# A change to a kernel

A Trainium2 kernel in raw Bass. Each change is traced through the code before it is run; then its result is given, and at the end why.

## The inputs

The reference program's inputs, by name, type and shape:

~~~text
x: float32 [8, 512, 512]
itok_B_0_15: int32 [8]
itok_B_34_63: int32 [8]
fside_Bx16xSxS_0: float32 [8, 16, 512, 512]
itok_B_0_7: int32 [8]
condB_dt: float32 [8]
mask_Bx1xSxS_bk0: bool [8, 1, 512, 512]
L0_cond_down_W: float32 [128, 512]
L0_cond_down_b: float32 [128]
L0_cond_up_W: float32 [512, 128]
L0_cond_up_b: float32 [512]
L0_cond_expert_W: float32 [16, 128, 128]
L0_cond_expert_b: float32 [16, 128]
L0_cond_domain_emb: float32 [16, 128]
L0_cond_ln_gamma: float32 [512]
L0_cond_ln_beta: float32 [512]
L1_cond_W_ada: float32 [512, 1024]
L1_cond_b_ada: float32 [1024]
L1_cond_Wq: float32 [512, 512]
L1_cond_bq: float32 [512]
L1_cond_Wk: float32 [512, 512]
L1_cond_bk: float32 [512]
L1_cond_Wv: float32 [512, 512]
L1_cond_bv: float32 [512]
L1_cond_Wo: float32 [512, 512]
L1_cond_bo: float32 [512]
L1_cond_W1: float32 [512, 2048]
L1_cond_b1: float32 [2048]
L1_cond_W2: float32 [2048, 512]
L1_cond_b2: float32 [512]
L1_cond_g2: float32 [512]
L1_cond_beta2: float32 [512]
L2_cond_Wi: float32 [8, 512, 2048]
L2_cond_bi: float32 [8, 2048]
L2_cond_Wo: float32 [8, 2048, 512]
L2_cond_bo: float32 [8, 512]
L2_cond_gamma: float32 [8, 512]
L2_cond_beta: float32 [8, 512]
L3_cond_A_grid: float32 [2, 512, 512]
L3_cond_B_grid: float32 [3, 512, 512]
~~~

## The kernel

This version passes the check below. Parts that the changes do not touch are left out, as marked.

~~~python
import math
from contextlib import ExitStack
import numpy as np
import concourse.bass as bass
from concourse import mybir
ALU = mybir.AluOpType
ACT = mybir.ActivationFunctionType
F32 = mybir.dt.float32
F16 = mybir.dt.float16
BF16 = mybir.dt.bfloat16
I32 = mybir.dt.int32
U8 = mybir.dt.uint8
LINKS_A = 18
LINKS_B = 134
P = 128
B, S, D = 8, 512, 512
T = S // P
C = D // P
NE0, A = 16, 128
H, HD = 16, 32
G = H // 4
FF = 2048
NF = FF // P
NE2 = 8
WS = 256.0
# ... lines 26 to 30 left out
    def __init__(self, order, unsignalled=(), preceding=None):
        self.uses = [0] * 8
        self.place = {}
        last = {bank: key for key, bank in preceding or order}
        self.first, seen = {}, set()
        for key, bank in order:
# ... lines 37 to 52 left out
HT = H * T
NQ = G * T
SLOTS_ALL = NQ + 4
# ... lines 56 to 66 stand in the diff
DVE_L0 = {5: (("stats0", 0), ("stats0", 1)), 6: (("stats0", 2), ("stats0", 3)),
          10: (("stats1", 0), ("stats1", 1)), 11: (("stats1", 2), ("stats1", 3))}
POOL_L0 = {2: (("up_bias",),), 9: (("rstd", 0),), 10: (("gain0", 0), ("gain0", 1)), 11: (("gain0", 2), ("gain0", 3)),
           14: (("rstd", 1),)}
OF_THIS = ("q", "k", "v", "R")
def attention_slots(final):
    order, ring = [], 0
    for u in range(SLOTS_ALL):
        if u < NQ:
            order += [(("S", u, i), i) for i in range(4)]
        for v, kb in pv_parts(u):
            if v % 2 == 0 and kb == 0:
                order.append((("ctx", v // 2), 7))
        keys = [("T", u - 2, 3)] if 1 < u <= NQ + 1 else []
        keys += [key for key in BESIDE.get(u, []) if not final or key[0] in OF_THIS] + ([("T", u - 1, i) for i in range(3)] if 0 < u <= NQ else [])
        for key in keys:
            order.append((key, 4 + ring % 3))
# ... lines 84 to 89 stand in the diff
    w2 = [(a["W2"][k * P:(k + 2) * P, :].rearrange("(k p) n -> p k n", p=P), k) for k in range(0, NF, 2)]
    return w1[:C] + w2[:2] + w1[C:C + 2] + w2[2:3] + w1[C + 2:] + w2[3:]
def staged(stage, late, i, at):
    v = stage[:, i, :] if i < C else late[:, i - C, :] if i < NS else stage[:, i - NS + 2, :]
    return v if isinstance(at, tuple) else v.rearrange("p (k n) -> p k n", k=2)
def staged_in(stage_in, i):
# ... lines 96 to 102 left out
def attention_order(final):
    order = [(("q", 0), 4), (("k", 0), 5), (("v", 0), 6), (("v", 1), 7)]
# ... lines 105 to 107 left out
def is_final(it):
    return isinstance(it, int)
def attention_pass(nc, a, ada_rows, x2_dram, sh):
    stage, late, stage_in, cols, cols_in = sh["stage"], sh["late"], sh["stage_in"], sh["cols"], sh["cols_in"]
    x1T, x1T_split, w_hi, w_split, x2_out = sh["hT"], sh["hT_split"], sh["w_hi"], sh["w_split"], sh["x2_out"]
    banks = Banks(attention_order(False), ("ctx",))
    banks_final = Banks(attention_order(True), ("ctx",), attention_order(False))
    with ExitStack() as ctx:
        def sb(name, shape, dt):
            return ctx.enter_context(nc.sbuf_tensor(name, shape, dt))
        def sem(name):
            return ctx.enter_context(nc.semaphore(name))
# ... lines 120 to 123 left out
        ident = sb("ident", [P, P], F32)
# ... lines 125 to 140 left out
        xT = [sb(f"xT_{h}", [P, C, S], F16) for h in ("hi", "lo")]
# ... lines 142 to 149 left out
        tiles = sh["w1_words"][:, 0:4 * NR, :]
# ... lines 151 to 158 left out
        hT = [ctx32[:, h * D // 2:(h + 1) * D // 2].bitcast(F16) for h in range(2)]
# ... lines 160 to 174 left out
        mv = sb("mv", [P, T, 2], F32)
        var = sb("var", [P, T], F32)
# ... lines 177 to 183 stand in the diff
        vec_later_in = sem("vec_later_in")
        dom_in = sem("dom_in")
# ... lines 186 to 213 left out
        g_split = sem("g_split")
# ... lines 215 to 236 left out
        carrier = sem("wait_carrier")
# ... lines 238 to 255 left out
        def claim(pe, it, key):
            bank, _, last = place(it, key)
            signal, per, k = read_by(last)
            if last[0] == "S":
                k += last[1] * T
            if last[0] == "T":
                k += last[1] * T // 2
            first = (banks_final if is_final(it) else banks).first[key]
            pe.wait_ge(signal, base.get(signal, 0) + it * per + (0 if first else k + 1))
            return psum[bank]
        def arrived(eng, it, key):
            bank, before, _ = place(it, key)
            eng.wait_ge(full[bank], it * banks.uses[bank] + before + 1)
            return psum[bank]
        def full_of(it, key):
            return full[place(it, key)[0]]
        def beside(it, u):
            return [key for key in BESIDE.get(u, []) if not is_final(it) or key[0] in OF_THIS]
        FIRST = [("xT", c) for c in range(C)] + [("down",), ("expert",)] + [("up", t) for t in range(T)]
        FIRST += [("x1T", c) for c in range(C)]
        FIRST_BANK = {key: i if i < 6 else i - 6 for i, key in enumerate(FIRST)}
# ... lines 277 to 407 left out
                l0_tile(pool, it, ("xT", C - 1))
# ... lines 409 to 453 left out
        def _(pe):
            begin(pe, "tensor")
            pe.wait_ge(ident_set, 3)
            def three(out, w, x, first, last):
                pe.matmul(out, w[0], x[0], start=first, stop=False)
                pe.matmul(out, w[0], x[1], start=False, stop=False)
                return pe.matmul(out, w[1], x[0], start=False, stop=last)
# ... lines 461 to 517 left out
            def sequence(it):
# ... lines 519 to 562 left out
                def values(v, kb):
# ... lines 564 to 571 left out
                    for i in range(4):
                        h = 4 * g + i
                        mm = pe.matmul(psum[7][HD * i:HD * i + HD, cols], v32[:, kb, h * HD:(h + 1) * HD],
# ... lines 575 to 577 left out
                def turn(u, i):
                    pe.wait_ge(prob_ready, 1 + it * HT + 4 * u + i + 1)
                    bank = claim(pe, it, ("T", u, i))
                    for t in range(T):
                        mm = pe.transpose(bank[:, t * P:(t + 1) * P], tiles[:, 4 * (u % NR) + i, t * P:(t + 1) * P],
                                          ident[:, :])
                    mm.then_inc(full_of(it, ("T", u, i)), 1)
                def out_products(c):
# ... lines 586 to 588 left out
                    for t in range(T):
                        if c == 0:
                            claim(pe, it, ("wo", t))
                        mm = three(psum[t][:, :], [x[:, c, t * P:(t + 1) * P] for x in xT],
# ... lines 593 to 618 left out
                        turn(u - 1, 2)
                for c in range(C):
# ... lines 621 to 626 stand in the diff
        @block.scalar
        def _(act):
            begin(act, "scalar")
            def l0_part(it, key):
                q = before_it(it)
                if key[0] == "xT":
                    bank = l0_tile(act, it, key)
                    act.activation(xT[0][:, key[1], :], bank[:, :], ACT.Copy).then_inc(x_hi, 1)
                if key[0] == "x1T":
                    bank = l0_tile(act, it, key)
                    act.activation(x1T[0][:, key[1], :], bank[:, :], ACT.Copy).then_inc(x1_hi, 1)
# ... lines 638 to 641 left out
                if key[0] == "expert":
                    act.wait_ge(expert_ready, q + 1)
                    act.wait_ge(g_split, q + 1)
# ... lines 645 to 678 left out
            def sequence(it):
                def take(key):
# ... lines 681 to 688 left out
                    elif name == "R":
# ... lines 690 to 693 left out
                        act.activation(rinv_T[:, :], bank[:, :], ACT.Copy).then_inc(rinv_T_ready, 1)
# ... lines 695 to 699 left out
                def context_hi(g):
                    act.wait_ge(ctx_ready, 1 + it * G + g + 1)
                    act.activation(xT[0][:, g, :], ctx32[:, :], ACT.Identity, bias=bv[:, g:g + 1]).then_inc(ctx_hi, 1)
                def evacuate(u, i):
                    bank = arrived(act, it, ("T", u, i))
                    act.wait_ge(pv_done, 1 + it * (NQ // 2) + max(0, u // 2 - 1))
                    act.activation(pT[:, (u // 2) % 2, i, :, (u % 2) * P:(u % 2 + 1) * P],
                                   bank[:, :].rearrange("p (t q) -> p t q", t=T), ACT.Copy).then_inc(pT_ready[1], 1)
                for u in range(SLOTS_ALL):
# ... lines 709 to 716 stand in the diff
                            h, j = 4 * (u // T) + i, u % T
                            act.wait_ge(scored, 1 + it * HT + 4 * u + i + 1)
# ... lines 719 to 807 left out
                    bank = l0_tile(dve, it, ("up", i))
# ... lines 809 to 954 left out
                        dve.scalar_tensor_tensor(out=sh["w1"][1][:, i, 0:2 * D], in0=stage[:, i, :], scalar=WS,
                                                 in1=sh["w1"][0][:, i, 0:2 * D], op0=ALU.mult, op1=ALU.subtract).then_inc(w_split, 1)
# ... lines 957 to 965 left out
STEPS = 2 * NF
LAG_DOWN = 2
NW = 6
# ... lines 969 to 972 left out
CHUNK = {k: (4 + 2 * k if k < NW else NF + k - 3) for k in range(NF)}
LAST_POOL = 3 + 14
KEPT = 4
NORM2 = 2 * NF - 9
def ffn_pass(nc, a, x2_dram, out, sh):
    stage, late, stage_in, cols, cols_in = sh["stage"], sh["late"], sh["stage_in"], sh["cols"], sh["cols_in"]
    w1, xT, w_hi, w_split = sh["w1"], sh["hT"], sh["w_hi"], sh["w_split"]
    order, ring = [], 0
    def in_ring(key):
        nonlocal ring
        order.append((key, 4 + ring % 4))
# ... lines 984 to 997 stand in the diff
            return ctx.enter_context(nc.sbuf_tensor(name, shape, dt))
        def sem(name):
            return ctx.enter_context(nc.semaphore(name))
        w2 = [sb(f"w2_{h}", [P, NF, D], F16) for h in ("hi", "lo")]
        wl = [sb(f"wl_{h}", [P, NW, 2 * D], F16) for h in ("hi", "lo")]
        raw = stage[:, 0:2, :]
        prod = stage[:, 2:4, :].rearrange("p n (h d) -> p (n h) d", h=2)
        tmp, outt = (stage[:, i, :].rearrange("p (h d) -> p h d", h=2) for i in (4, 5))
        x2_first = stage[:, C:C + 2, :].rearrange("p n (h d) -> p (n h) d", h=2)
        ident = sb("ident2", [P, P], F32)
        dmat = sb("dmat", [P, 10, P], F16)
        bi = sb("bi", [P, NF], F32)
        g2, beta2, b2, b1, dt, idx = (cols[n] for n in ("g2", "beta2", "b2", "b1", "dt", "idx"))
# ... lines 1011 to 1016 stand in the diff
        grid = sb("grid", [P, 3, D], F32)
        halo_w = sb("halo_w", [8, P], F16)
        halo = sb("halo", [8, T, D], F16)
        vsp, msp = ([late[:, i + j, :].bitcast(F16).rearrange("p (t d) -> p t d", t=T) for j in range(2)] for i in (4, 6))
        edge = sb("edge", [P, 4], F32)
        last_grid = [w.rearrange("p c f -> p (c f)").bitcast(F32).rearrange("p (h t d) -> p h t d", h=2, t=T)[:, half, :, :]
                     for w in (w1[0][:, :, :], w1[1][:, :, :]) for half in range(2)] + [prod[:, :, :]]
        last_prod = [w[:, :, :].rearrange("p k d -> p (k d)").bitcast(F32) for w in w2]
        last_ghost = sb("last_ghost", [P, 6], F32)
        half_id, minus_half_id, minus_id = (x2[:, 0, i * P:(i + 1) * P] for i in range(3))
        stats = sb("stats2", [P, T, 6], F32)
        mv = sb("mv2", [P, T, 2], F32)
# ... lines 1029 to 1041 stand in the diff
        chunk_hi = sem("chunk_hi")
        chunk_split = sem("chunk_split")
# ... lines 1044 to 1051 stand in the diff
        acc_full = sem("acc_full")
        x3_ready = sem("x3_ready")
        x3b_ready = sem("x3b_ready")
        r_ready = sem("r_ready")
        x2b_ready = sem("x2b_ready")
        h2_ready = sem("h2_ready")
# ... lines 1058 to 1063 left out
        y_done = sem("y_part_done")
# ... lines 1065 to 1079 left out
        carrier = sem("ffn_wait_carrier")
# ... lines 1081 to 1084 left out
        def begin(eng, name):
            for s in BEGUN[name]:
                eng.sem_inc(s, 1)
        def is_last(it):
            return isinstance(it, int) and it == B - 1
        def is_first(it):
            return isinstance(it, int) and it == 0
# ... lines 1092 to 1098 stand in the diff
                    pe.wait_ge(signal, base[signal] + (it - 1) * per + k + 1)
                elif not is_first(it):
                    pe.wait_ge(signal, base[signal] + (it - 1) * per)
            elif not is_first(it) or not banks.first[key] or signal in base:
                pe.wait_ge(signal, base.get(signal, 0) + it * per + (0 if banks.first[key] else k + 1))
            return psum[bank]
        def arrived(eng, it, key):
            bank, before, _ = banks.place[key]
            eng.wait_ge(full[bank], it * banks.uses[bank] + before + 1)
            return psum[bank]
        def full_of(key):
            return full[banks.place[key][0]]
        def downs(n):
            return n + 1 - n // NF
        PIECES, PIECE_OF_ROW = [], {}
# ... lines 1114 to 1120 left out
        HALF_OF_W1 = 1 + max(i for i, (_, at) in enumerate(weight_pieces(a)) if isinstance(at, tuple))
# ... lines 1122 to 1138 left out
        def _(sp):
            for i in range(NS, len(PIECES)):
# ... lines 1141 to 1144 left out
                signal, _ = staged_in(stage_in, i)
                sp.dma_start(PIECES[i][1], PIECES[i][0]).then_inc(signal, 16)
            sp.dma_start(dmat[:, :, :], a["dmat"]).then_inc(dmat_in, 16)
            sp.dma_start(halo_w[:, :], a["halo"]).then_inc(dmat_in, 16)
            sp.wait_ge(idx_clipped, 1)
            def sequence(it):
                e = sp.value_load(idx[0:1, 0:1] if is_first(it) else idx[0:1, bass.ds(it, 1)], min_val=0, max_val=NE2 - 1)
                def load_chunk(k):
                    sp.wait_ge(chunk_split, 1 + it * NF + max(0, k - 1))
# ... lines 1154 to 1159 left out
                def load_next_x2():
                    sp.wait_ge(x2b_ready, it * T + T)
                    if is_first(it):
                        sp.wait_ge(w_split, C + 2)
                    nxt = (it + 1) % B
# ... lines 1165 to 1175 stand in the diff
                if not is_first(it):
                    loads += [(ALPHA[t - 1] if t else -1, 1, stencil_load, (sp, it - 1, "alpha", t)) for t in range(T)]
                    loads += [(BETA[t - 1] if t else ALPHA[-1], 1, stencil_load, (sp, it - 1, "beta", t)) for t in range(T)]
# ... lines 1179 to 1189 stand in the diff
        def alpha_products(pool, it, t):
            pool.wait_ge(f_ready, it * T + t + 1)
# ... lines 1192 to 1198 left out
        def beta_products(pool, it, t):
            pool.wait_ge(beta_in, (it * T + t + 1) * 32)
            pool.wait_ge(alpha_done, it * T + T)
            pool.wait_ge(y_done, 1 + it * T + t)
# ... lines 1203 to 1205 left out
            pool.tensor_tensor(prod[:, 2, :], prod[:, 1, :], prod[:, 0, :], ALU.subtract).then_inc(beta_prod, 1)
            pool.tensor_tensor(prod[:, 3, :], prod[:, 1, :], prod[:, 0, :], ALU.add).then_inc(beta_prod, 1)
        def move_x2(pool, src, t):
            pool.tensor_tensor(x2[:, t, :], src[:, t, :], b2[:, :], ALU.add).then_inc(x2b_ready, 1)
        @block.gpsimd
        def _(pool):
            begin(pool, "gpsimd")
            pool.memset(ident[:, :], 0.0).then_inc(ident_set, 1)
# ... lines 1214 to 1220 stand in the diff
            for t in range(T):
# ... lines 1222 to 1232 stand in the diff
                for t in range(0 if is_last(it) else T):
                    pool.wait_ge(r_ready, 1 + it * T + t + 1)
# ... lines 1235 to 1240 left out
            for dst, k in ((half_id, 0.5), (minus_half_id, -0.5), (minus_id, -1.0)):
                pool.tensor_scalar(dst, ident[:, :], k, None, ALU.mult).then_inc(last_pool, 1)
# ... lines 1243 to 1252 left out
        def stencil(pe, bank, t, rows_beside, begins=True):
# ... lines 1254 to 1261 left out
            for i, (w, x) in enumerate(terms):
                mm = pe.matmul(bank[:, :], w, x, start=begins and i == 0, stop=(i == len(terms) - 1))
# ... lines 1264 to 1270 left out
        def _(pe):
            def three(out, w, x, first, last):
# ... lines 1273 to 1301 stand in the diff
                        pe.wait_ge(w_split, PIECE_OF_ROW[n] + 1)
                    pe.wait_ge(g_split, 1 + it * STEPS + n + 1)
                    w = [x[:, k, :] for x in w2] if n < NF else [x[:, k % NW, D:2 * D] for x in wl]
                    for t in range(T):
                        if n == 0 and t == 0:
                            pe.wait_ge(r_ready, 1 + it * T)
                        mm = three(psum[t][:, :], [x[:, n % 4, t * P:(t + 1) * P] for x in gT], w, k == 0, k == NF - 1)
                        if k == NF - 1:
# ... lines 1310 to 1322 stand in the diff
                        pe.sem_inc(full_of(("L3", t)), 1)
                        return
# ... lines 1325 to 1328 left out
                    stencil(pe, bank, t, True).then_inc(full_of(("L3", t)), 1)
                for half in range(2):
                    if half:
# ... lines 1332 to 1361 stand in the diff
            sequence(B - 1)
            def last_stencil(t, rows, ends):
# ... lines 1364 to 1368 left out
                for i, (w, x) in enumerate(terms):
                    mm = pe.matmul(psum[t][:, :], w, x, start=False, stop=ends and i == len(terms) - 1)
                if ends:
                    mm.then_inc(full[t], 1)
            pe.wait_ge(last_pool, 3)
            for t in range(T):
# ... lines 1375 to 1379 left out
                for i, (w, x) in enumerate(terms):
                    mm = pe.matmul(psum[t][:, :], w, x, start=i == 0, stop=False)
# ... lines 1382 to 1392 left out
        def alpha_hi(act, it, t):
            act.wait_ge(alpha_prod, it * 12 + 3 * t + 3)
            act.activation(msp[0][:, t, :], prod[:, 1, :], ACT.Copy).then_inc(grid_hi, 1)
            act.wait_ge(v_ready, it * T + t + 1)
            act.activation(vsp[0][:, t, :], tmp[:, 0, :], ACT.Copy).then_inc(grid_hi, 1)
        @block.scalar
        def _(act):
            begin(act, "scalar")
            def piece_hi(i):
                _, src, hi, _ = PIECES[i]
                act.wait_ge(*staged_in(stage_in, i))
                act.activation(hi, src, ACT.Copy, scale=WS).then_inc(w_hi, 1)
# ... lines 1405 to 1417 stand in the diff
                    func, vec = (ACT.Gelu_apprx_sigmoid, b1) if n < NF else (ACT.Gelu, bi)
                    act.activation(g32[:, n % 2, :], bank[:, :], func, scale=1.0 / WS,
                                   bias=vec[:, n % NF:n % NF + 1]).then_inc(gelu_ready, 1)
                    if is_first(it):
                        if n == 1:
                            act.wait_ge(sh["x2_out"], 1 + B * 64)
                        for i in PIECE_AT.get(n, ()):
                            piece_hi(i)
                    for k in range(NF):
                        if CHUNK[k] == n:
                            act.wait_ge(chunk_in[k % 2], (it * (NF // 2) + k // 2 + 1) * 16)
                            if k >= NW:
                                act.wait_ge(down_done, it * (STEPS - 2) + downs(NF + k - NW))
                            act.activation(wl[0][:, k % NW, :], raw[:, k % 2, :], ACT.Copy, scale=WS)\
                                .then_inc(chunk_hi, 1)
                    if n in ALPHA and not is_first(it):
# ... lines 1434 to 1441 stand in the diff
            sequence(B - 1)
            for t in range(T + 2):
                if t < T:
                    act.wait_ge(last_m2_ready, t + 1)
                    act.activation(msp[0][:, t, :], last_views(t)[1][0], ACT.Copy).then_inc(last_m2_hi, 1)
                    act.wait_ge(last_w_ready, t + 1)
                    act.activation(vsp[0][:, t, :], tmp[:, 0, :], ACT.Copy).then_inc(last_w_hi, 1)
# ... lines 1449 to 1453 left out
        def _(dve):
# ... lines 1455 to 1526 left out
            def total(it, row, t):
                s = tmp[:, 0, :]
                r = it - 1
                dve.wait_ge(y_done, 1 + r * T + t + 1)
# ... lines 1531 to 1538 left out
            dve.wait_ge(cols_in, 16 * len(cols))
            dve.tensor_scalar(idx[:, :], idx[:, :], 0, NE2 - 1, ALU.max, ALU.min).then_inc(idx_clipped, 1)
            def piece_lo(i):
                _, src, hi, lo = PIECES[i]
                dve.wait_ge(w_hi, i + 1)
# ... lines 1544 to 1562 stand in the diff
                    if n >= 4 and (n - 4) % NF != NF - 1:
                        dve.wait_ge(down_done, it * (STEPS - 2) + downs(n - 4))
                    link(dve.tensor_copy(gT[0][:, n % 4, :], g32[:, n % 2, :]))
                    dve.tensor_tensor(gT[1][:, n % 4, :], g32[:, n % 2, :], gT[0][:, n % 4, :], ALU.subtract)\
                        .then_inc(g_split, 1)
                    if is_first(it):
                        for i in PIECE_AT.get(n, ()):
                            piece_lo(i)
                    for k in range(NF):
                        if CHUNK[k] == n:
                            dve.wait_ge(chunk_hi, it * NF + k + 1)
                            dve.scalar_tensor_tensor(out=wl[1][:, k % NW, :], in0=raw[:, k % 2, :], scalar=WS,
                                                     in1=wl[0][:, k % NW, :], op0=ALU.mult, op1=ALU.subtract)\
                                .then_inc(chunk_split, 1)
# ... lines 1577 to 1583 left out
                    if is_last(it):
                        continue
                    if n == NORM2:
                        dve.wait_ge(x2_in, it * 16 + 16)
                        norm_stats(link, x2n, range(T))
                    if n == NORM2 + 1:
# ... lines 1590 to 1599 stand in the diff
            def residual(it, t):
                dve.wait_ge(acc_full, it * 2 * T + T + t + 1)
                dve.wait_ge(x3b_ready, it * T + t + 1)
                dve.scalar_tensor_tensor(out=f[:, t, :], in0=psum[t][:, :], scalar=1.0 / WS, in1=x2[:, t, :],
# ... lines 1604 to 1628 left out
            def last_products(t):
# ... lines 1630 to 1674 left out
                dve.tensor_tensor(vsp[1][:, t, :], w, vsp[0][:, t, :], ALU.subtract).then_inc(last_split, 1)
            for t in range(T + 2):
                if t < T:
                    last_products(t)
# ... lines 1679 to 1685 stand in the diff
def four_layers(nc, a, out):
    ada_rows = nc.dram_tensor("ada_rows", (B, 2 * D), F32).ap()
    x2 = nc.dram_tensor("x2_rows", (B, S, D), F32).ap()
    with ExitStack() as ctx:
        stage = ctx.enter_context(nc.sbuf_tensor("stage", [P, 6, 2 * D], F32))
        late = ctx.enter_context(nc.sbuf_tensor("late", [P, 8, 2 * D], F32))
        shapes = [(n, [P, D], F32) for n in ("g2", "beta2", "b2")] + [("b1", [P, NF], F32), ("dt", [P, B], F32), ("idx", [1, B], I32)]
        cols = {n: ctx.enter_context(nc.sbuf_tensor(n, shape, dtype)) for n, shape, dtype in shapes}
        stage_in = [ctx.enter_context(nc.semaphore(f"stage{i}_in")) for i in range(NS + 1)]
        w1_words = ctx.enter_context(nc.sbuf_tensor("w1_words", [P, 16, D], F32))
# ... lines 1696 to 1703 stand in the diff
def stencil_blocks():
    d1, d2 = np.zeros((S, S)), np.zeros((S, S))
    for i in range(1, S - 1):
# ... lines 1707 to 1720 left out
def laid_out(inputs):
    w = {n: np.ascontiguousarray(np.asarray(v)) for n, v in inputs.items()}
    col = lambda v: v.reshape(-1, P).T
    half = D // 2
# ... lines 1725 to 1757 left out
~~~

## The check

Each version is built for the chip and then run in the instruction-level simulator with its race detector on. The run must end, and the outputs must be finite and agree with the reference within bounds. A version can fail by a data race, a semaphore race, a deadlock, NaN or inf, wrong values, a read of memory that it has not written, or a refusal by the build. The simulator fills memory that was never written with NaN and refuses most reads of bytes that still belong to an earlier tile. The race detector takes semaphore waits and drains, with what follows from them, as order. Queue order serves between TensorE's matmuls and transposes, except in the row-tile case below; on another engine it does not order a compute instruction's write after an earlier compute instruction's read, whatever the distance. It also counts as data races, when nothing orders them, two engines on one PSUM bank and 32-partition quadrant, reads included; two matmuls from different row tiles of one tiling mode into one bank and quadrant; and two Pool instructions in which different Q7 cores both read or both write the same 16 partitions, the cores being counted from each operand's start partition. A wait on an engine's compute instruction covers its earlier compute instructions. Most reads of SBUF or PSUM bytes last written under another tensor's name are refused, padding included.

## Change 1, to the kernel above

~~~diff
--- before.py
+++ after.py
@@ -56,11 +56,11 @@
 NR = 3
 def pv_parts(u):
     return [(v, kb) for v in range(NQ // 2) for kb in range(T) if 2 * v + 3 + kb // 2 == u]
-BESIDE = {0: [("v", 2), ("xT", 0), ("xT", 1)], 1: [("v", 3), ("xT", 2), ("xT", 3)],
+BESIDE = {0: [("xT", 0), ("xT", 1), ("v", 2)], 1: [("xT", 2), ("xT", 3), ("v", 3)],
           2: [("down",), ("q", 1)], 3: [("expert",), ("k", 1)], 4: [("up", 0), ("up", 1)],
           5: [("R", 0), ("up", 2), ("up", 3)], 6: [("q", 2)], 7: [("k", 2)], 9: [("R", 1)], 10: [("q", 3)],
           11: [("k", 3)], 13: [("R", 2)], 17: [("R", 3)]}
-ACT_AFTER = {0: 3, 1: 3, 2: 3, 3: 2, 5: 0, 6: 3, 9: 0, 10: 3, 13: 0, 17: 0}
+ACT_AFTER = {0: 2, 1: 2, 2: 3, 3: 2, 5: 0, 6: 3, 9: 0, 10: 3, 13: 0, 17: 0}
 DVE_AFTER = {4: 2, 5: 2}
 ACT_L0 = {8: (("scale0", 0), ("scale0", 1)), 9: (("scale0", 2), ("scale0", 3)),
           13: (("scale1", 0),), 14: (("scale1", 1),), 16: (("scale1", 2), ("scale1", 3))}
@@ -84,6 +84,7 @@
             ring += 1
     return order
 NS = 12
+AHEAD = 2
 PIECE_AT = {0: (4, 5), **{n: (n + 5,) for n in range(1, 11)}}
 def weight_pieces(a):
     w1 = [(a["W1"][c * P:(c + 1) * P, half * 1024:(half + 1) * 1024], (c, half)) for half in range(2) for c in range(C)]
@@ -177,7 +178,7 @@
         rstd = sb("rstd", [P, T], F32)
         shift = sb("shift", [P, T], F32)
         newt = sb("newt", [P, T], F32)
-        psum = [ctx.enter_context(nc.psum_tensor(f"bank{i}", [P, S], F32)) for i in range(8)]
+        psum = sh["psum"]
         full = [sem(f"bank{i}_full") for i in range(8)]
         raw_in = [sem(f"raw{i}_in") for i in range(6)]
         vec_in = sem("vec_in")
@@ -621,6 +622,15 @@
                     l0_products(it, ("x1T", c))
                 out_products(2)
                 out_products(3)
+                if is_final(it):
+                    for n in range(AHEAD):
+                        for c in range(C):
+                            if n == 0:
+                                pe.wait_ge(x1T_split, (it + 2) * C)
+                                pe.wait_ge(w_split, c + 1)
+                            mm = three(psum[4 + n][:, :], [w[:, c, n * P:(n + 1) * P] for w in sh["w1"]],
+                                       [x[:, c, :] for x in x1T], c == 0, c == C - 1)
+                        mm.then_inc(sh["ups_ahead"], 1)
             with pe.Fori(0, B - 1) as it:
                 sequence(it)
             sequence(B - 1)
@@ -709,8 +719,8 @@
                     if 1 < u <= NQ + 1:
                         evacuate(u - 2, 3)
                     for i in range(5):
-                        if i == ACT_AFTER.get(u, 4):
-                            for key in beside(it, u):
+                        for key in beside(it, u):
+                            if i == (3 if key[0] == "v" else ACT_AFTER.get(u, 4)):
                                 take(key)
                         if i < 4 and u < NQ:
                             tile = tiles[:, 4 * (u % NR) + i, :]
@@ -984,14 +994,12 @@
         ring += 1
     for n in range(STEPS):
         if n == NF:
-            order += [(("x3T", c), c) for c in range(C)]
+            order.append((("x3T", 0), 0))
             in_ring(("L3", 0))
             in_ring(("L3", 1))
         in_ring(("up", n))
         if n in STENCIL:
             in_ring(("L3", STENCIL[n]))
-    for c in range(C):
-        in_ring(("h2T", c))
     banks = Banks(order)
     with ExitStack() as ctx:
         def sb(name, shape, dt):
@@ -1011,6 +1019,8 @@
         l2_rows = sb("l2_rows", [P, 3, D], F32)
         x2n, x2 = (late[:, i:i + 2, :].rearrange("p n (h d) -> p (n h) d", h=2) for i in (0, 2))
         h2 = sb("h2", [P, T, D], F32)
+        x3_halves = h2[:, :, :].rearrange("p t d -> p (t d)").bitcast(F16).rearrange("p (h t d) -> p h t d", h=2, t=T)
+        h2_halves = [stage[:, 2 + i, :].bitcast(F16).rearrange("p (t d) -> p t d", t=T) for i in range(2)]
         f = sb("f", [P, T, D], F32)
         g32 = sb("g32", [P, 2, S], F32)
         gT = [sb(f"g2T_{h}", [P, 4, S], F16) for h in ("hi", "lo")]
@@ -1029,13 +1039,12 @@
         var = sb("var2", [P, T], F32)
         rstd = sb("rstd2", [P, T], F32)
         newt = sb("newt2", [P, T], F32)
-        psum = [ctx.enter_context(nc.psum_tensor(f"ffn_bank{i}", [P, S], F32)) for i in range(8)]
+        psum = sh["psum"]
         full = [sem(f"ffn_bank{i}_full") for i in range(8)]
         idx_clipped = sem("idx_clipped")
         dmat_in = sem("dmat_in")
         halo_in = sem("halo_in")
         ident_set = sem("ffn_ident_set")
-        zeroed = sem("zeroed")
         x2_in = sem("x2_in")
         rows_in = sem("rows_in")
         chunk_in = [sem(f"chunk{i}_in") for i in range(2)]
@@ -1044,8 +1053,8 @@
         alpha_in = sem("alpha_grids_in")
         beta_in = sem("beta_grids_in")
         hi_done = sem("ffn_hi_done")
-        h2T_split = sem("h2T_split")
-        x3T_split = sem("x3T_split")
+        splits_and_zeroed = sem("splits_and_halo_zeroed")
+        transposed_in = [sem("transposed_hi_in"), sem("transposed_lo_in")]
         gelu_ready = sem("gelu_ready")
         g_split = sem("ffn_g_split")
         down_done = sem("down_done")
@@ -1092,7 +1101,7 @@
         def claim(pe, it, key):
             bank, _, last = banks.place[key]
             k = last[1]
-            signal, per = {"h2T": (h2T_split, C), "x3T": (x3T_split, C), "up": (gelu_ready, STEPS),
+            signal, per = {"x3T": (splits_and_zeroed, 2 * T), "up": (gelu_ready, STEPS),
                            "L3": (sum_ready, T)}[last[0]]
             if last[0] == "L3":
                 if not is_first(it) and not banks.first[key]:
@@ -1165,11 +1174,22 @@
                     sp.dma_start(x2n[:, :, :], x2_dram[nxt].rearrange("(t p) d -> p t d", p=P)).then_inc(x2_in, 16)
                 def load_halo():
                     sp.wait_ge(alpha_done, it * T)
-                    sp.wait_ge(zeroed, 1)
                     for k, part in enumerate((*vsp, *msp)):
                         sp.dma_start(halo[k:k + 1, 1:T, :], part[P - 1:P, 0:T - 1, :]).then_inc(halo_in, 16)
                         sp.dma_start(halo[4 + k:5 + k, 0:T - 1, :], part[0:1, 1:T, :]).then_inc(halo_in, 16)
-                loads = [(CHUNK[k - 2] if k >= 2 else -1, 0, load_chunk, (k,)) for k in range(NF)]
+                def transpose_x3():
+                    arrived(sp, it, ("up", NF - 1))
+                    sp.sem_inc(carrier, 1)
+                    for half, t in ((0, 0), (0, 1), (1, 0), (1, 1), (0, 2), (1, 2)):
+                        if half:
+                            sp.wait_ge(splits_and_zeroed, it * (2 * T) + t + 2)
+                        else:
+                            sp.wait_ge(hi_done, it * (2 * T) + t + 1)
+                        sp.sem_inc(carrier, 1)
+                        sp.dma_start(xT[half][:, :, t * P:(t + 1) * P], x3_halves[:, half, t, :], transpose=True)\
+                            .then_inc(transposed_in[half], 16)
+                loads = [(NF, -1, transpose_x3, ())]
+                loads += [(CHUNK[k - 2] if k >= 2 else -1, 0, load_chunk, (k,)) for k in range(NF)]
                 loads += [(ALPHA[1], 2, load_rows, ())]
                 if not is_last(it):
                     loads += [(ALPHA[1], 3, load_next_x2, ())]
@@ -1179,11 +1199,20 @@
                     loads += [(ALPHA[-1], 2, load_halo, ())]
                 for _, _, load, args in sorted(loads, key=lambda x: x[:2]):
                     load(*args)
+                if not is_last(it):
+                    arrived(sp, it, ("up", STEPS - 1))
+                    sp.sem_inc(carrier, 1)
+                    sp.wait_ge(splits_and_zeroed, it * (2 * T) + 2 * T + 1)
+                    sp.sem_inc(carrier, 1)
+                    for half in range(2):
+                        for t in range(T):
+                            sp.dma_start(xT[half][:, :, t * P:(t + 1) * P], h2_halves[half][:, t, :], transpose=True)\
+                                .then_inc(transposed_in[half], 16)
             sequence(0)
             with sp.Fori(1, B - 1) as it:
                 sequence(it)
             sequence(B - 1)
-            sp.wait_ge(x3T_split, B * C)
+            sp.wait_ge(splits_and_zeroed, 1 + (B - 1) * 2 * T + T)
             sp.wait_ge(sum_ready, 1 + (B - 1) * T)
             for g in (3, 1, 2, 4, 0):
                 sp.dma_start(last_grid[g], a["grids"][g].rearrange("(t p) d -> p t d", p=P)).then_inc(last_grid_in[g], 16)
@@ -1214,7 +1243,7 @@
             pool.wait_ge(ident_set, 1)
             pool.affine_select(out=ident[:, :], in_=ident[:, :], compare_op=ALU.not_equal, fill=1.0, base=0,
                                pattern=[[-1, P]], channel_multiplier=1).then_inc(ident_set, 1)
-            pool.memset(halo[:, :, :].rearrange("p t d -> p (t d)").bitcast(F32), 0.0).then_inc(zeroed, 1)
+            pool.memset(halo[:, :, :].rearrange("p t d -> p (t d)").bitcast(F32), 0.0).then_inc(splits_and_zeroed, 1)
             pool.wait_ge(cols_in, 16 * len(cols))
             pool.wait_ge(stage_in[NS], 16)
             pool.wait_ge(w_split, 2 * C)
@@ -1222,11 +1251,14 @@
                 move_x2(pool, x2_first, t)
             def sequence(it):
                 if not is_first(it):
+                    for half_in in transposed_in:
+                        pool.wait_ge(half_in, it * (2 * T - 1) * 16)
                     for t in range(T):
                         alpha_products(pool, it - 1, t)
                     for t in range(T):
                         beta_products(pool, it - 1, t)
-                arrived(pool, it, ("x3T", C - 1))
+                arrived(pool, it, ("x3T", 0))
+                pool.wait_ge(splits_and_zeroed, 1 + it * (2 * T) + T)
                 pool.wait_ge(rows_in, it * 32 + 32)
                 for t in range(T):
                     pool.tensor_tensor(x2[:, t, :], x2[:, t, :], l2_rows[:, 0, :], ALU.add).then_inc(x3b_ready, 1)
@@ -1273,29 +1305,41 @@
                 pe.matmul(out, w[0], x[0], start=first, stop=False)
                 pe.matmul(out, w[0], x[1], start=False, stop=False)
                 return pe.matmul(out, w[1], x[0], start=False, stop=last)
-            def h2_transposes(bank, c):
-                for t in range(T):
-                    mm = pe.transpose(bank[:, t * P:(t + 1) * P], h2[:, t, c * P:(c + 1) * P], ident[:, :])
-                return mm
             pe.wait_ge(sh["hT_split"], (B + 1) * C)
             def sequence(it):
                 def up(n):
+                    if is_first(it) and n < AHEAD:
+                        pe.wait_ge(sh["ups_ahead"], n + 1)
+                        pe.sem_inc(full_of(("up", n)), 1)
+                        return
                     bank = claim(pe, it, ("up", n))
                     k = n % NF
-                    if is_first(it) and n in (0, NF // 2):
-                        pe.wait_ge(w_split, C if n == 0 else HALF_OF_W1)
+                    if is_first(it) and n == NF // 2:
+                        pe.wait_ge(w_split, HALF_OF_W1)
                     if n >= NF:
                         pe.wait_ge(chunk_split, 1 + it * NF + k + 1)
                     for c in range(C):
-                        if n % NF == 0:
-                            if n:
-                                pe.wait_ge(x3T_split, it * C + c + 1)
-                            elif not is_first(it):
-                                pe.wait_ge(h2T_split, it * C)
                         w = [x[:, c, k * P:(k + 1) * P] for x in w1] if n < NF else \
                             [x[:, k % NW, c * P:(c + 1) * P] for x in wl]
                         mm = three(bank[:, :], w, [x[:, c, :] for x in xT], c == 0, c == C - 1)
                     mm.then_inc(full_of(("up", n)), 1)
+                def first_ups(half):
+                    ws = [[[x[:, n, c * P:(c + 1) * P] for x in wl] if half else [x[:, c, n * P:(n + 1) * P] for x in w1]
+                           for c in range(C)] for n in range(2)]
+                    first = [claim(pe, it, ("up", half * NF + n)) for n in range(2)]
+                    if half:
+                        pe.wait_ge(chunk_split, 1 + it * NF + 2)
+                        pe.wait_ge(splits_and_zeroed, 1 + it * (2 * T) + T)
+                    pe.wait_ge(transposed_in[0], (it * (2 * T - 1) + half * (T - 1)) * 16)
+                    for n in range(2):
+                        for c in range(C):
+                            pe.matmul(first[n][:, :], ws[n][c][0], xT[0][:, c, :], start=c == 0, stop=False)
+                            pe.matmul(first[n][:, :], ws[n][c][1], xT[0][:, c, :], start=False, stop=False)
+                    pe.wait_ge(transposed_in[1], (it * (2 * T - 1) + half * (T - 1)) * 16)
+                    for n in range(2):
+                        for c in range(C):
+                            mm = pe.matmul(first[n][:, :], ws[n][c][0], xT[1][:, c, :], start=False, stop=c == C - 1)
+                        mm.then_inc(full_of(("up", half * NF + n)), 1)
                 def down(n):
                     k = n % NF
                     if is_first(it) and n in PIECE_OF_ROW:
@@ -1310,13 +1354,21 @@
                             mm.then_inc(acc_full, 1)
                     if k < NF - 1:
                         mm.then_inc(down_done, 1)
-                def down_tile(t, ks):
+                def down_tile(half, t, ks):
                     for k in ks:
-                        pe.wait_ge(g_split, 1 + it * STEPS + NF + k + 1)
-                        mm = three(psum[t][:, :], [x[:, k % 4, t * P:(t + 1) * P] for x in gT],
-                                   [x[:, k % NW, D:2 * D] for x in wl], False, k == NF - 1)
+                        pe.wait_ge(g_split, 1 + it * STEPS + half * NF + k + 1)
+                        if is_first(it) and half * NF + k in PIECE_OF_ROW:
+                            pe.wait_ge(w_split, PIECE_OF_ROW[half * NF + k] + 1)
+                        w = [x[:, k % NW, D:2 * D] for x in wl] if half else [x[:, k, :] for x in w2]
+                        mm = three(psum[t][:, :], [x[:, k % 4, t * P:(t + 1) * P] for x in gT], w, False, k == NF - 1)
                         if k == NF - 1:
                             mm.then_inc(acc_full, 1)
+                        elif t == T - 1 and not half:
+                            mm.then_inc(down_done, 1)
+                def last_downs(half):
+                    lasts = range(NF - KEPT, NF - 1)
+                    for t, ks in ((0, lasts), (1, lasts), (0, (NF - 1,)), (1, (NF - 1,)), (2, (*lasts, NF - 1)), (3, (*lasts, NF - 1))):
+                        down_tile(half, t, ks)
                 def run_stencil(t):
                     bank = claim(pe, it, ("L3", t))
                     if is_first(it):
@@ -1332,30 +1384,25 @@
                         if is_first(it):
                             pe.wait_ge(ident_set, 2)
                         run_stencil(0)
-                        for t in range(T):
-                            pe.wait_ge(x3_ready, it * T + T)
-                            for c in range(C):
-                                mm = pe.transpose(psum[c][:, t * P:(t + 1) * P], x2[:, t, c * P:(c + 1) * P], ident[:, :])
-                                if t == T - 1:
-                                    mm.then_inc(full_of(("x3T", c)), 1)
+                        pe.wait_ge(x3_ready, it * T + T)
+                        for c in range(C):
+                            mm = pe.transpose(psum[0][:, c * P:(c + 1) * P], x2[:, T - 1, c * P:(c + 1) * P], ident[:, :])
+                        mm.then_inc(full_of(("x3T", 0)), 1)
                         run_stencil(1)
                     for n in range(half * NF, half * NF + NF):
-                        up(n)
-                        if n - LAG_DOWN >= half * NF and not (is_last(it) and n - LAG_DOWN >= STEPS - KEPT):
+                        if n == NF or n == 0 and not is_first(it):
+                            first_ups(half)
+                        if n % NF > 1 or n < NF and is_first(it):
+                            up(n)
+                        if half * NF <= n - LAG_DOWN < half * NF + NF - KEPT:
                             down(n - LAG_DOWN)
                         if n in STENCIL:
                             run_stencil(STENCIL[n])
-                    if half and is_last(it):
-                        lasts = range(NF - KEPT, NF - 1)
-                        for t, ks in ((0, lasts), (1, lasts), (0, (NF - 1,)), (1, (NF - 1,)), (2, (*lasts, NF - 1)), (3, (*lasts, NF - 1))):
-                            down_tile(t, ks)
-                        return
-                    if half:
-                        pe.wait_ge(h2_ready, it * T + T)
-                        for c in range(C):
-                            h2_transposes(claim(pe, it, ("h2T", c)), c).then_inc(full_of(("h2T", c)), 1)
-                    for n in range(half * NF + NF - LAG_DOWN, half * NF + NF):
-                        down(n)
+                    if half == 0 or is_last(it):
+                        last_downs(half)
+                    else:
+                        for n in range(STEPS - KEPT, STEPS):
+                            down(n)
             sequence(0)
             with pe.Fori(1, B - 1) as it:
                 sequence(it)
@@ -1405,13 +1452,14 @@
             act.wait_ge(cols_in, 16 * len(cols))
             def sequence(it):
                 prev = it - 1
-                def copy_hi(key, c):
-                    bank = arrived(act, it, key)
-                    act.activation(xT[0][:, c, :], bank[:, :], ACT.Copy).then_inc(hi_done, 1)
                 for n in range(STEPS):
                     if n == NF:
-                        for c in range(C):
-                            copy_hi(("x3T", c), c)
+                        for t in range(T - 1):
+                            act.wait_ge(x3_ready, it * T + t + 1)
+                            act.activation(x3_halves[:, 0, t, :], x2[:, t, :], ACT.Copy).then_inc(hi_done, 1)
+                        bank = arrived(act, it, ("x3T", 0))
+                        act.activation(xT[0][:, :, (T - 1) * P:], bank[:, :].rearrange("p (c q) -> p c q", c=C), ACT.Copy)\
+                            .then_inc(hi_done, 1)
                         act.wait_ge(rows_in, it * 32 + 32)
                     bank = arrived(act, it, ("up", n))
                     act.wait_ge(g_split, 1 + it * STEPS + max(0, n - 1))
@@ -1434,8 +1482,14 @@
                         alpha_hi(act, prev, ALPHA.index(n))
                     if n in SUM and not is_first(it):
                         relu_store(act, prev, prev, SUM.index(n))
-                for c in range(0 if is_last(it) else C):
-                    copy_hi(("h2T", c), c)
+                    if n in (NORM2 + 3, NORM2 + 4) and not is_last(it):
+                        if n == NORM2 + 3:
+                            act.wait_ge(y_done, 1 + it * T)
+                            if is_first(it):
+                                act.wait_ge(w_split, len(PIECES))
+                        for t in range(2 * (n - NORM2 - 3), 2 * (n - NORM2 - 2)):
+                            act.wait_ge(h2_ready, it * T + t + 1)
+                            act.activation(h2_halves[0][:, t, :], h2[:, t, :], ACT.Copy).then_inc(hi_done, 1)
             sequence(0)
             with act.Fori(1, B - 1) as it:
                 sequence(it)
@@ -1544,19 +1598,28 @@
                 dve.scalar_tensor_tensor(out=lo, in0=src, scalar=WS, in1=hi, op0=ALU.mult, op1=ALU.subtract).then_inc(w_split, 1)
             def sequence(it, link):
                 prev = it - 1
-                def lo_of(key, k, c, signal):
-                    dve.wait_ge(hi_done, it * 2 * C + k + 1)
-                    dve.tensor_tensor(xT[1][:, c, :], psum[banks.place[key][0]][:, :], xT[0][:, c, :], ALU.subtract)\
-                        .then_inc(signal, 1)
+                def x3_of(t):
+                    dve.wait_ge(acc_full, it * (2 * T) + t + 1)
+                    dve.wait_ge(x2b_ready, it * T + t + 1)
+                    dve.scalar_tensor_tensor(out=x2[:, t, :], in0=psum[t][:, :], scalar=1.0 / WS,
+                                             in1=x2[:, t, :], op0=ALU.mult, op1=ALU.add).then_inc(x3_ready, 1)
+                def x3_lo(t):
+                    dve.wait_ge(x3_ready, it * T + t + 1)
+                    dve.wait_ge(hi_done, it * (2 * T) + t + 1)
+                    dve.tensor_tensor(x3_halves[:, 1, t, :], x2[:, t, :], x3_halves[:, 0, t, :], ALU.subtract)\
+                        .then_inc(splits_and_zeroed, 1)
                 for n in range(STEPS):
                     if n == NF:
-                        for t in range(T):
-                            dve.wait_ge(acc_full, it * 2 * T + t + 1)
-                            dve.wait_ge(x2b_ready, it * T + t + 1)
-                            dve.scalar_tensor_tensor(out=x2[:, t, :], in0=psum[t][:, :], scalar=1.0 / WS,
-                                                     in1=x2[:, t, :], op0=ALU.mult, op1=ALU.add).then_inc(x3_ready, 1)
-                        for c in range(C):
-                            lo_of(("x3T", c), c, c, x3T_split)
+                        x3_of(0)
+                        x3_of(1)
+                        x3_lo(0)
+                        x3_lo(1)
+                        x3_of(2)
+                        x3_lo(2)
+                        x3_of(3)
+                        dve.wait_ge(hi_done, it * (2 * T) + T)
+                        dve.tensor_tensor(xT[1][:, :, (T - 1) * P:], psum[0][:, :].rearrange("p (c q) -> p c q", c=C),
+                                          xT[0][:, :, (T - 1) * P:], ALU.subtract).then_inc(splits_and_zeroed, 1)
                     if n in SUM and not is_first(it):
                         total(it, dt[:, bass.ds(prev, 1)], SUM.index(n))
                     dve.wait_ge(gelu_ready, 1 + it * STEPS + n + 1)
@@ -1590,10 +1653,14 @@
                         norm_rstd(link, 1e-5)
                     if n in (NORM2 + 2, NORM2 + 3):
                         norm_scale(link, h2, x2n, g2[:, :], beta2[:, :], range(2 * (n - NORM2 - 2), 2 * (n - NORM2 - 1)), h2_ready)
+                    if n in (NORM2 + 4, NORM2 + 5):
+                        for t in range(2 * (n - NORM2 - 4), 2 * (n - NORM2 - 3)):
+                            dve.wait_ge(hi_done, it * (2 * T) + T + t + 1)
+                            dve.wait_ge(h2_ready, it * T + t + 1)
+                            dve.tensor_tensor(h2_halves[1][:, t, :], h2[:, t, :], h2_halves[0][:, t, :], ALU.subtract)\
+                                .then_inc(splits_and_zeroed, 1)
                 if is_last(it):
                     return
-                for c in range(C):
-                    lo_of(("h2T", c), C + c, c, h2T_split)
                 for t in range(T):
                     residual(it, t)
                 dve.wait_ge(r_ready, 1 + it * T + T)
@@ -1679,7 +1746,7 @@
                 if t == 0:
                     last_stats((2, 3))
                 if t >= 2:
-                    dve.wait_ge(full[t - 2], B + 1)
+                    dve.wait_ge(full[t - 2], (B if t == 2 else 0) + 1)
                     dve.wait_ge(out_ready, 1 + (B - 1) * T + t - 2)
                     dve.scalar_tensor_tensor(out=tmp[:, 1, :], in0=psum[t - 2][:, :], scalar=dt[:, B - 1:B],
                                              in1=f[:, t - 2, :], op0=ALU.mult, op1=ALU.add).then_inc(step_ready, 1)
@@ -1696,8 +1763,9 @@
         w1 = [w1_words[:, 8 * i:8 * i + 8, :].rearrange("p n d -> p (n d)").bitcast(F16).rearrange("p (c f) -> p c f", c=C)
               for i in range(2)]
         hT = [ctx.enter_context(nc.sbuf_tensor(f"hT_{h}", [P, C, S], F16)) for h in ("hi", "lo")]
-        sh = {"stage": stage, "late": late, "cols": cols, "w1_words": w1_words, "w1": w1, "hT": hT, "stage_in": stage_in}
-        for n in ("cols_in", "hT_split", "w_hi", "w_split", "x2_out"):
+        psum = [ctx.enter_context(nc.psum_tensor(f"bank{i}", [P, S], F32)) for i in range(8)]
+        sh = {"psum": psum, "stage": stage, "late": late, "cols": cols, "w1_words": w1_words, "w1": w1, "hT": hT, "stage_in": stage_in}
+        for n in ("cols_in", "hT_split", "w_hi", "w_split", "x2_out", "ups_ahead"):
             sh[n] = ctx.enter_context(nc.semaphore(n))
         attention_pass(nc, a, ada_rows, x2, sh)
         ffn_pass(nc, a, x2, out, sh)
~~~

### Trace

1. Hunks in order.
- `BESIDE`, `ACT_AFTER`: xT tiles precede v in slots 0 and 1; ring banks 4 to 6.
- `AHEAD = 2`.
- `psum` shared by both passes.
- Attention PE writes `psum[4]`, `psum[5]`, increments `ups_ahead`.
- ACT takes v at i=3, other keys by `ACT_AFTER`.
- FFN order: one `("x3T", 0)` in bank 0, no h2T.
- `x3_halves` views `h2`; `h2_halves` views `stage[:, 2:4]`.
- `splits_and_zeroed` replaces three semaphores; `transposed_in[0..1]` is new.
- SP issues DMA transposes into xT; `load_halo` loses its `zeroed` wait.
- Pool: added waits.
- PE: `first_ups`, `last_downs`, 4 x3T transposes instead of 16.
- ACT and DVE: split halves in row layout.
- Final wait on `full[t - 2]`; `psum` moves to `four_layers`.

2. Slots 0 and 1. Slot 0's ring becomes xT0→4, xT1→5, v2→6; `attention_slots` builds its keys from the same list. At u=0 ACT takes xT at i=2 and v at i=3, so its order matches the list. In the final pass only v remains and i=3 holds. PE's slot loop is left out; nothing printed contradicts the order.

3. Are banks 4 and 5 free for the ups ahead? There is no claim. The wait is `pe.wait_ge(x1T_split, (it + 2) * C)` with it=B-1, which is (B+1)*C, the total FFN itself waits for on `hT_split`. That total means DVE finished every x1T split, and DVE follows ACT through `x1_hi`. `FIRST_BANK` puts x1T in banks 4 to 7; the final pass's placement stands in left-out lines. If it is the same, PE's x1T claims had already waited for earlier readers of those banks. Weights: `w_split, c + 1` for c=0..3 covers pieces 0..3, the first half of W1, and n=0,1 uses columns 0..255. The removed wait on C is thereby met on the same engine.

4. Ring alignment. Per pass 32 ups plus 4 L3 make 36, nine per bank; h2T's four leave it a multiple of 4. up 0 is in bank 4 and up 1 in bank 5, as `psum[4 + n]` writes. FFN turns `ups_ahead` into `full_of` by a wait and `sem_inc`, so ACT's `arrived` counts hold.

5. Shared PSUM at FFN start. Bank 6 and 7 claims come after `hT_split`, and signals in `base` demand the reader's begin. Banks 0..3 get their first down only after `r_ready >= 1`. A single tensor name also removes any read under another name.

6. Can `splits_and_zeroed` be met by the wrong increment? SP's first lo wait is 2: memset plus split 0. If the memset were late, splits 0 and 1 could meet it. DVE's `x3_of(0)` waits `x2b_ready`, incremented by Pool's `move_x2`, which comes after the memset; a wait on a Pool compute instruction covers its earlier compute instructions. The memset is therefore always first. Values: splits of pass it run from 1+8it+1 to 1+8it+8. Pool and PE wait 1+8it+4, SP waits 8it+9 for h2; the last pass stops at 1+56+4=61, SP's final wait.

7. `load_halo` without `zeroed`: it runs only for it>=1, after SP itself waited for splits in pass 0, which includes the memset.

8. `transposed_in` counts. Three per half for x3, four for h2: seven a pass. `(it*7 + half*3)*16` gives 48 at it=0 half 1, then 112 at it=1 half 0, then 160. Several DMAs share one semaphore, and the Trainium skill's DMA page warns that a partial count can be filled by a later DMA. Here each wait is for the whole number issued: h2's transposes wait for up 31, which follows the 48 wait, and the next x3 ones wait for up 15, which follows the 112 wait.

9. Destination xT. Readers in half 0 end with up 15; SP does `arrived(sp, it, ("up", NF - 1))`. Second-half readers end with up 31, again waited. ACT and DVE write columns 384.. after `x3T` arrived, which follows PE's ups. PE waits split T before reading them. All DMA transposes are on SP, so one stream; fp16, 128 partitions, column offset 256t bytes. These meet the Trainium skill's DMA transpose rules (HWDGE, SBUF destination, 2-byte, 32-byte alignment). The `[P, C, P]` destination holds the four 128-column blocks; the skill does not say how the builder takes this 3-D form.

10. `x3_halves` in `h2`. Shape: 2048 words are 4096 fp16, 2x4x512. DVE rewrites h2 at n=25 (NORM2=23); its gelu wait follows up 25, and `first_ups` had waited for both transposes. In the next pass ACT writes half 0 after `x3_ready`, by which time DVE's subtracts, themselves after `hi_done`, have read h2. DVE's own write after its earlier read is closed through splits, SP, `transposed_in`, PE, gelu.

11. `h2_halves` in `stage[:, 2:4]`, which is `prod`. ACT waits `y_done, 1 + it * T` (all of pass it-1) and at it=0 `w_split, len(PIECES)`=16. The y increment stands in left-out lines; `beta_products` relies on it for reuse of prod. Pool waits `it*7*16` on both semaphores before the next `alpha_products`, so DMA sources are safe.

12. Is there a circle in the normalisation? DVE scales at n=25, 26; ACT copies at 26, 27; DVE subtracts at 27, 28. Each waits on an earlier step. `hi_done` gives 4+4 a pass and waits 8it+t+1, 8it+4, 8it+4+t+1: consistent.

13. Downs. In half 0, downs 0..11 run at n=2..13, then `last_downs(0)`. `down_done`: 12 plus three from t=3, i.e. 15; the second half adds 15, giving 30 = STEPS-2. DVE at n=15 needs downs(11)=12, met; n=16 needs 13, after DVE's x3 work, which needs the same PE block. `acc_full` rises in t order 0,1,2,3. n=19 skips its wait, yet `x3_of(3)` had waited for all.

14. Bank 0: PE's transposes wait `x3_ready` 4, ACT reads, DVE reads after `hi_done`, and down 16 waits g_split 17, which DVE issues later. No two engines meet there. Pool's x2 update waits splits T, covering ACT's and DVE's reads. `full[0]` receives B increments plus one, the others one: matches `(B if t == 2 else 0) + 1`.

15. SP order: `transpose_x3` sorts at (16,-1), so chunks 2..7 (keys 4..14) go before and chunk 8 (19) after. Nothing printed that is needed for x3 sits behind it.

16. Semaphores: three removed, four added, one more net; the total cannot be formed. SBUF does not grow.

17. No fault is found in the printed lines. The riskiest access is the unclaimed write to `psum[4]` and `psum[5]`, closed by `pe.wait_ge(x1T_split, (it + 2) * C)` if the final x1T tiles keep banks 4 to 7. A pass is expected; the remaining risk is an unordered access there or a refusal of the transpose's form.

Verdict before the run: it passes the check (chance of passing: 73 in 100).

### Result

The version passed the check. It also gave the right result on a Trainium2 chip.

## Why change 1 passed

A near version deadlocked:

~~~text
DeadlockException: Deadlock detected!
simulate(): machine quiescent with 5 timeline(s) still parked — deadlock:
  The program has branches, so an instruction said to be still to come may never run.
  Core 0: DVE is stuck at I-12492 (EventSemaphore, just before kernel.py:1750): ffn_bank1_full (Sem196) is 1 and must be >= 9. Everything found on this core that adds to it has run; PE I-9819 (Matmult, kernel.py:1416) is the last in program order.
  Core 0: PE is stuck at I-12508 (EventSemaphore, just after kernel.py:1416): barrier_Pool_Activation_PE_DVE_SP_release (Sem97) is 0 and must be >= 1. PL I-12515 (EventSemaphore) would add 4, but comes 1 instruction after I-12514, where PL is stuck.
[cut]
~~~

From that version to this one (the hunks that bear on the fault; 8 others are left out):

~~~diff
--- before.py
+++ after.py
@@ -1746,5 +1747,5 @@
                     last_stats((2, 3))
                 if t >= 2:
-                    dve.wait_ge(full[t - 2], B + 1)
+                    dve.wait_ge(full[t - 2], (B if t == 2 else 0) + 1)
                     dve.wait_ge(out_ready, 1 + (B - 1) * T + t - 2)
                     dve.scalar_tensor_tensor(out=tmp[:, 1, :], in0=psum[t - 2][:, :], scalar=dt[:, B - 1:B],
~~~

The easiest place to break is the final wait on the FFN bank counters. The change shrinks x3T from four bank tiles to one: `order.append((("x3T", 0), 0))`, and PE increments only `full_of(("x3T", 0))`. Over B=8 passes bank 0's counter gets 8 increments and banks 1 to 3 get none. `last_stencil` then adds one to each through `mm.then_inc(full[t], 1)`. The end values are 9, 1, 1, 1. `dve.wait_ge(full[t - 2], (B if t == 2 else 0) + 1)` asks for 9 on bank 0 and 1 elsewhere, so every wait is met, and on banks 1 to 3 only by the last stencil.

The near version kept `B + 1` for every bank. Its message fits exactly: `ffn_bank1_full` "is 1 and must be >= 9", and all that adds to it has run, ending with PE I-9819. DVE stops at t=3, which implies that bank 0's wait was met. PE is parked at a barrier release, a consequence. In the kernel before the change `B + 1` was right, since x3T used banks 0 to 3 once a pass.

The rule comes from the code and the message: a wait's threshold must not exceed the increments that its semaphore receives in all. That the near version would hang on a chip is likely, but not run.

The trace in hindsight. Step 14 decided it: "`full[0]` receives B increments plus one, the others one", which is the count that the near version missed. One number is off in that step: "down 16 waits g_split 17". The line is `pe.wait_ge(g_split, 1 + it * STEPS + n + 1)`, which is 18 at it=0 and n=16; the order drawn from it still holds. The other recounts stand: 48, 112 and 160; 61; 15 and 30. Steps 2, 3 and 11 rested partly on left-out lines (PE's slot loop, the final x1T placement, the `y_done` increment). The pass settles that the builder takes the 3-D transpose destination doubted in step 9, and that the checker finds the writes to `psum[4]` and `psum[5]` ordered.

To carry over. When a change reduces the number of banks a tile uses, recount each bank's semaphore over all passes and check every literal wait on it, including those after the last pass that bypass the helper functions.
